# A change to a kernel

A Trainium2 kernel in raw Bass. Each change is traced through the code before it is run; then its result is given, and at the end why.

## The inputs

The reference program's inputs, by name, type and shape:

~~~text
x: float32 [3125, 256]
src: int32 [53125]
dst: int32 [53125]
L0_gnn_W: float32 [256, 256]
L0_gnn_b: float32 [256]
L0_mix_Wqkv: float32 [768, 256]
L0_mix_ln1_g: float32 [256]
L0_mix_ln1_b: float32 [256]
L0_mix_W1: float32 [256, 256]
L0_mix_b1: float32 [256]
L0_mix_W2: float32 [256, 256]
L0_mix_b2: float32 [256]
L0_mix_ln2_g: float32 [256]
L0_mix_ln2_b: float32 [256]
L0_ffn_Wr: float32 [256, 8]
L0_ffn_br: float32 [8]
L0_ffn_ln_g: float32 [8, 256]
L0_ffn_ln_b: float32 [8, 256]
L0_ffn_W1: float32 [8, 256, 1024]
L0_ffn_b1: float32 [8, 1024]
L0_ffn_W2: float32 [8, 1024, 256]
L0_ffn_b2: float32 [8, 256]
~~~

## The kernel

This version passes the check below. Parts that the changes do not touch are left out, as marked.

~~~python
from contextlib import ExitStack
import concourse.bass as bass
from concourse import mybir
ALU = mybir.AluOpType
ACT = mybir.ActivationFunctionType
AX = mybir.AxisListType
F32 = mybir.dt.float32
BF16 = mybir.dt.bfloat16
I32 = mybir.dt.int32
ds = bass.ds
P = 128
class Chain:
    def __init__(self, engine, sem, base=0):
        self.engine, self.sem, self.base, self.n = engine, sem, base, 0
    def link(self, ins):
        ins.then_inc(self.sem, 1)
        self.n += 1
        self.engine.wait_ge(self.sem, self.base + self.n)
    def count(self, ins):
        ins.then_inc(self.sem, 1)
        self.n += 1
def gps_layer(nc, x, src, dst, gnn_w, gnn_b, wqkv_t, ln1_g, ln1_b, w1_t, b1, w2_t, b2, ln2_g, ln2_b,
              wr, br, ffn_g, ffn_b, ffn_w1, ffn_b1, ffn_w2, ffn_b2, out):
    N, D = x.shape
    EDGES = src.shape[0]
    H = 8
    HD = D // H
    E, _, F = ffn_w1.shape
    EPS = 1e-5
    EPS_ATTN = 1e-6
    KC = D // P
    FC = F // P
    NT = -(-N // P)
    TAIL = N - (NT - 1) * P
    NP_ = NT * P
    HALF = NT // 2
    assert NT % 2 == 1 and KC == 2 and TAIL <= 64
    EP = 125
    EC = EDGES // EP
    CH = 85
    NCH = EC // CH
    assert EP * EC == EDGES and CH * NCH == EC
    DBITS = 12
    SC = 512
    PAD_KEY = float(NP_ << DBITS)
    ET = -(-EDGES // P)
    STEPS = ET + NT - 1
    R = 8
    GROUPS = STEPS // R
    assert STEPS % R == 0 and GROUPS > 2 * NT and GROUPS % 2 == 1 and (NP_ << DBITS) < 1 << 24 and NP_ <= 1 << DBITS
    PC = -(-STEPS // P)
    XT = -(-(2 * N) // P) + E - 1
    XT += XT % 2
    SLOTS = XT * P
    with ExitStack() as ctx:
        def sb(name, shape, dt=F32):
            return ctx.enter_context(nc.sbuf_tensor(name, shape, dt))
        def sem(name):
            return ctx.enter_context(nc.semaphore(name))
        def sems(name, n=2):
            return [sem(f"{name}{i}") for i in range(n)]
        y_table = nc.dram_tensor("y_table", [NP_, D], F32, kind="Internal").ap()
        x2_rows = nc.dram_tensor("x2_rows", [NP_, D], F32, kind="Internal").ap()
        path_dram = nc.dram_tensor("path_dram", [1, PC * P], I32, kind="Internal").ap()
        moe_in = nc.dram_tensor("moe_in", [SLOTS, D], F32, kind="Internal").ap()
        moe_out = nc.dram_tensor("moe_out", [SLOTS, D], F32, kind="Internal").ap()
# ... lines 67 to 69 left out
        def carve(arena, at, n, dt=F32):
            v = arena[:, at:at + n]
            return v if dt == F32 else v.bitcast(dt)
        LO_F, HI_F = CH * P // 2, -(-CH * NT // 2)
# ... lines 74 to 85 left out
        exp_q = [carve(arena_a, at + b * D, D) for b in range(2)]; at += 2 * D
        rel_k = [carve(arena_a, at + b * D, D) for b in range(2)]; at += 2 * D
        rel_q = [carve(arena_a, at + b * D, D) for b in range(2)]; at += 2 * D
        VW = P + 4
# ... lines 90 to 104 left out
        H_AT = E * FC * D + E * F - NT * D
# ... lines 106 to 115 left out
        for _ in range(4):
# ... lines 117 to 142 left out
        SETS = 5
# ... lines 144 to 158 left out
        mv = sb("mv", [P, NT, 2])
        rstd = sb("rstd", [P, NT])
        nw_v = sb("nw_v", [P, NT])
        nw_i = sb("nw_i", [P, NT], I32)
        nw_a = sb("nw_a", [P, NT])
# ... lines 164 to 166 left out
        stats_flat = stats[:, :, :].rearrange("p t six -> p (t six)")
        mv_flat = mv[:, :, :].rearrange("p t two -> p (t two)")
        kvbd = sb("kvbd", [P, KC, VW])
        zden = sb("zden", [P, 2, H])
        g1_col = sb("g1_col", [P, KC])
        o1_col = sb("o1_col", [P, KC])
        b1_col = sb("b1_col", [P, KC])
        wr_sb = sb("wr_sb", [P, KC, E])
        br_r = sb("br_r", [P, E])
        eg_col = sb("eg_col", [P, E * KC])
        eb_col = sb("eb_col", [P, E * KC])
        NE = NT * E
        logit = sb("logit", [P, NE])
        prob = sb("prob", [P, NE])
        hot1 = sb("hot1", [P, NE])
        hot2 = sb("hot2", [P, NE])
        rt_a = sb("rt_a", [P, NE])
        rt_b = sb("rt_b", [P, NE])
        rank_w = sb("rank_w", [P, NE])
        valid = sb("valid", [P, NE])
        c_m = sb("c_m", [P, NT])
        shift = slot_f = sb("slot_f", [P, NT])
        c_s = sb("c_s", [P, NT])
        p_1 = sb("p_1", [P, NT])
        p_2 = sb("p_2", [P, NT])
        wt_1 = sb("wt_1", [P, NT])
        wt_2 = sb("wt_2", [P, NT])
        slot_1 = sb("slot_1", [P, NT], I32)
        slot_2 = sb("slot_2", [P, NT], I32)
        e_f = sb("e_f", [P, E])
        e_cum = sb("e_cum", [P, E])
        e_base = sb("e_base", [P, E])
        e_i = sb("e_i", [P, E], I32)
        xt_iota = carve(arena_w, 6144, XT * E)[0:1]
        xt_cmp = carve(arena_w, 6144 + XT * E, XT * E)[0:1]
        xt_f = sb("xt_f", [1, XT])
        expert_of = sb("expert_of", [1, XT + 2], I32)
        const_end = sb("const_end", [1, 2])
        ps = ctx.enter_context(nc.psum_tensor("ps", [P, 8, 512], F32))
        s_edges = sem("s_edges"); s_x = sem("s_x"); s_wts = sem("s_wts"); s_reps = sem("s_reps")
        s_const = sem("s_const"); s_pool = sem("s_pool"); s_hzero = sem("s_hzero")
        s_dve0 = sem("s_dve0")
        oh_ready = sems("oh_ready"); oh_used = sems("oh_used"); s_deg = sem("s_deg")
        s_ln = sem("s_ln"); s_dinv = sem("s_dinv"); s_y = sem("s_y"); s_ytab = sem("s_ytab")
        s_sort = sem("s_sort"); s_turned = sem("s_turned")
        s_path = sem("s_path"); s_last = sem("s_last"); s_tiles = sem("s_tiles"); s_pdram = sem("s_pdram")
        s_prow = sem("s_prow")
        m_tp = sems("m_tp"); m_nT = sems("m_nT"); m_qkv = sems("m_qkv"); m_exp = sems("m_exp")
        m_phi = sems("m_phi"); m_kv = sems("m_kv"); s_vone = sem("s_vone"); s_bd = sem("s_bd")
        a_num = sems("a_num"); a_x1 = sems("a_x1"); a_tp = sems("a_tp"); a_x1T = sems("a_x1T")
        a_h = sems("a_h"); a_hT = sems("a_hT"); a_y = sems("a_y"); a_out = sems("a_out")
        s_tile = sem("s_tile"); s_xn = sem("s_xn"); s_means = sem("s_means"); a_s = sems("a_s")
        idx_ready = sem("idx_ready"); gathered = sems("gathered", 2 * R)
        hot_ready = sem("hot_ready"); summed = sem("summed"); added = sem("added")
        c_sc = sems("c_sc"); c_tp = sems("c_tp"); c_T = sems("c_T"); c_mm = sems("c_mm")
        c_x = sems("c_x"); c_n = sem("c_n"); c_fifth = sem("c_fifth"); c_w = sem("c_w"); c_x2 = sems("c_x2"); c_x2o = sems("c_x2o")
        c_xt = sems("c_xt"); c_tp2 = sems("c_tp2"); c_T2 = sems("c_T2"); c_lg = sems("c_lg")
        c_lc = sems("c_lc")
        s_zero = sem("s_zero"); s_small = sem("s_small"); s_moe0 = sem("s_moe0"); s_bias = sem("s_bias")
        in_place = sems("in_place")
        s_route = sem("s_route"); s_exp = sem("s_exp")
        s_cnt = sem("s_cnt"); s_rank = sem("s_rank"); s_slot = sem("s_slot"); s_etab = sem("s_etab")
        s_scat = sem("s_scat"); s_w1 = sem("s_w1"); s_w2 = sem("s_w2")
        x_in = sems("x_in"); x_tp = sems("x_tp"); x_T = sems("x_T"); x_h = sems("x_h", 4)
        x_g = sems("x_g", 4); x_w1 = sems("x_w1"); x_y = sems("x_y"); x_yb = sems("x_yb"); x_out = sems("x_out")
        f_x = sems("f_x", SETS); f_y = sem("f_y"); f_out = sems("f_out", SETS)
        f_1, f_2 = gathered[0:SETS], gathered[R:R + SETS]
        F1_BASE, F2_BASE = 16 * (GROUPS - GROUPS // 2), 16 * (GROUPS // 2)
        def rep(v, n):
            return v.rearrange("(a n) -> a n", a=1).broadcast_to([P, n])
        def bank(k):
            return ps[:, k, :]
        PH_ROWS = 8
        turns = []
        def node_tiles(engine, body):
            body(0, 0, 0, False)
            body(0, 1, 1, False)
            with engine.Fori(1, HALF) as i:
                body(i, 0, i * 2, False)
                body(i, 1, i * 2 + 1, False)
            body(HALF, 0, NT - 1, True)
        def staggered(engine, front, back, peel=False):
            def turn(i, tail=False):
                front(i, 1, i * 2 + 1, False)
                back(i, 0, i * 2, False)
                front(i + 1, 0, i * 2 + 2, tail)
                back(i, 1, i * 2 + 1, False)
            front(0, 0, 0, False)
            turn(0)
            with engine.Fori(1, HALF - 1 if peel else HALF) as i:
                turn(i)
            if peel:
                turn(HALF - 1, True)
            back(HALF, 0, NT - 1, True)
        def repeat(engine, n, body):
            body(0)
            with engine.Fori(1, n) as i:
                body(i)
        def step_sum(u):
            return ps[:, 4 + u // 2, (u % 2) * D:(u % 2 + 1) * D]
        def i_is_late(t):
            return not (isinstance(t, int) and t == 0)
        block = ctx.enter_context(nc.Block())
        @block.vector
        def _(dve):
            V = nc.vector
            ch = Chain(dve, s_dve0)
            def inv_sqrt(c, dst, var, eps):
                c.link(V.tensor_scalar(nw_v[:, :], var, eps, None, ALU.add))
                c.link(V.tensor_single_scalar(nw_i[:, :], nw_v[:, :].bitcast(I32), 1, ALU.logical_shift_right))
                c.link(V.tensor_scalar(dst[:, :].bitcast(I32), nw_i[:, :], -1.0, float(0x5F3759DF), ALU.mult, ALU.add))
                for _ in range(4):
                    c.link(V.tensor_tensor(nw_a[:, :], dst[:, :], dst[:, :], ALU.mult))
                    c.link(V.tensor_tensor(nw_a[:, :], nw_a[:, :], nw_v[:, :], ALU.mult))
                    c.link(V.tensor_scalar(nw_a[:, :], nw_a[:, :], -0.5, 1.5, ALU.mult, ALU.add))
                    c.link(V.tensor_tensor(dst[:, :], dst[:, :], nw_a[:, :], ALU.mult))
            V.memset(rows_s[0], PAD_KEY).then_inc(s_sort, 1)
            V.memset(kvbd[:, :, :], 0.0).then_inc(s_bd, 1)
            dve.wait_ge(s_edges, 32)
            dve.wait_ge(s_sort, 1)
            V.scalar_tensor_tensor(out=rows_s[0][0:EP, 0:EC], in0=src_i[0:EP, :], scalar=float(1 << DBITS),
                                   in1=dst_e[0:EP, :], op0=ALU.mult, op1=ALU.add).then_inc(s_sort, 1)
            n_sort = [2]
            cur = [0, 0]
            def settle():
                dve.wait_ge(s_sort, n_sort[0])
            def exchange(which, dist):
                a = (rows_s, cols_s)[which]
                s = a[cur[which]].rearrange("p (a two d) -> p a two d", two=2, d=dist)
                o = a[1 - cur[which]].rearrange("p (a two d) -> p a two d", two=2, d=dist)
                V.tensor_tensor(o[:, :, 0, :], s[:, :, 0, :], s[:, :, 1, :], ALU.min).then_inc(s_sort, 1)
                V.tensor_tensor(o[:, :, 1, :], s[:, :, 0, :], s[:, :, 1, :], ALU.max).then_inc(s_sort, 1)
                n_sort[0] += 2
                settle()
                cur[which] = 1 - cur[which]
            def negate(view):
                V.tensor_scalar(view, view, -1.0, None, ALU.mult).then_inc(s_sort, 1)
                n_sort[0] += 1
                settle()
# ... lines 306 to 319 left out
            def half_view(a, h):
                return a.rearrange("p (a two h) -> p a two h", two=2, h=h)[:, :, 1, :]
            def mid_view(a, h):
                return a.rearrange("p (a q h) -> p a q h", q=4, h=h)[:, :, 1:3, :]
# ... lines 324 to 357 left out
            V.scalar_tensor_tensor(out=shift[:, :], in0=mv[:, :, 0], scalar=-1.0, in1=rstd[:, :],
                                   op0=ALU.mult, op1=ALU.mult).then_inc(s_means, 1)
            dve.wait_ge(s_deg, 1)
            ch.link(V.tensor_copy(deg[:, :], bank(7)[:, 0:NT]))
            ch.link(V.tensor_scalar(has[:, :], deg[:, :], 0.0, None, ALU.is_gt))
            ch.link(V.tensor_scalar(deg[:, :], deg[:, :], 1.0, None, ALU.max))
            inv_sqrt(ch, deg, deg[:, :], 0.0)
            V.tensor_tensor(dinv[:, :], deg[:, :], has[:, :], ALU.mult).then_inc(s_dinv, 1)
            turn(True)
            negate(half_view(cols_s[0], 4))
# ... lines 368 to 392 left out
            V.tensor_copy(tile_i[:, :], tile_f[:, :]).then_inc(s_tiles, 1)
            dve.wait_ge(m_kv[0], HALF + 1)
            dve.wait_ge(m_kv[1], HALF)
            dve.wait_ge(s_bd, 1)
            for c in range(KC):
# ... lines 398 to 402 left out
            def group_at(g):
                dve.reg_load(tiles, path[0:1, ds(g * R, R)])
                at_tile = [dve.snap(r, min_val=0, max_val=ET - 1) for r in tiles]
                at_block = [nc.s_assert_within(
                    dve.snap(g * R + u - at_tile[u]), 0, NT - 1,
                    skip_runtime_bounds_check_because="a step moves either the tile or the block on")
                            for u in range(R)]
                return at_tile, at_block
            def make_hots(g, half):
                at_tile, at_block = group_at(g)
                for u in range(R):
                    V.tensor_scalar(hot_of[half][u], iota[:, 0:P], block_at[:, ds(at_block[u], 1)],
                                    src_f[:, ds(at_tile[u], 1)], ALU.add, ALU.is_equal).then_inc(hot_ready, 1)
            def sum_rows(g):
                at_block = group_at(g)[1]
                for u in range(R):
                    if u == 0:
                        dve.wait_ge(summed, g * R + R)
                    if u > 1 or i_is_late(g):
                        dve.wait_ge(added, g * R + (u - 1))
                    block_h = (h_all, h_odd)[u % 2][:, ds(at_block[u] * D, D)]
                    V.tensor_tensor(block_h, block_h, step_sum(u), ALU.add).then_inc(added, 1)
            def moments(c, rows, t):
                c.count(V.bn_stats(stats_flat[:, ds(t * 6, 6)], rows))
            def keep(out_, in_):
                return V.tensor_scalar(out_, in_, 1.0, None, ALU.mult)
            def means(c):
                dve.wait_ge(s_tile, c.base)
                for t in range(NT):
                    last = V.bn_aggr(mv[:, t, :], stats[:, t, :])
                c.link(last)
                inv_sqrt(c, rstd, mv[:, :, 1], EPS)
            def normed(out_, in_, t):
                return V.tensor_scalar(out_, in_, mv_flat[:, ds(t * 2, 1)], rstd[:, ds(t, 1)],
                                       ALU.subtract, ALU.mult)
            def tile_of(a, t):
                return a[:, ds(t * D, D)]
            per = 5
            base = [0]
            def pass2(i, b, t, tail):
                if i_is_late(t):
                    sum_rows(t - 1)
# ... lines 445 to 477 left out
            base_x1 = base[0]
            def ffn_front(i, b, t, tail):
                dve.wait_ge(a_tp[b], i)
                normed(work[b][1], tile_of(xn_all, t), t).then_inc(a_x1[b], 1)
            def ffn_back(i, b, t, tail):
                sum_rows(t + (NT - 1))
                c = Chain(dve, s_tile, base_x1 + t * 2)
                w2 = work[b][2]
                dve.wait_ge(a_y[b], i + 1)
                c.link(V.tensor_tensor(w2, bank(2 + b)[:, 0:D], b2_r, ALU.add))
                keep(tile_of(xn_all, t), w2).then_inc(a_out[b], 1)
                moments(c, w2, t)
                make_hots(t + (NT + 1), b)
# ... lines 491 to 501 left out
            base_x2 = base[0]
            def combine_front(i, b, t, tail):
                normed(work[b][2], tile_of(xn_all, t), t).then_inc(c_n, 1)
            def combine_back(i, b, t, tail):
                c = Chain(dve, s_tile, base_x2 + t * 3)
                w0, w1, w2 = work[b]
                dve.wait_ge(c_fifth, t + 1)
                dve.wait_ge(c_x[b], i * 16 + 16)
                c.link(V.tensor_tensor(w0, w0, bank(4 + b)[:, 0:D], ALU.max))
                c.link(V.tensor_tensor(w0, w0, rows_g[b], ALU.add))
                dve.wait_ge(c_w, t + 1)
                dve.wait_ge(c_x2o[b], 16 * i)
                V.tensor_tensor(w1, w0, w2, ALU.add).then_inc(c_x2[b], 1)
                dve.wait_ge(c_x2[b], i + 1)
                keep(tile_of(h_all, t), w1)
                moments(c, w1, t)
            staggered(dve, combine_front, combine_back)
            base[0] += NT * 3
            c = Chain(dve, s_tile, base[0])
            means(c)
            base[0] += c.n
            base_xt = base[0]
            def route_front(i, b, t, tail):
                c = Chain(dve, s_tile, base_xt + t)
                w2 = work[b][2]
                dve.wait_ge(c_tp2[b], i)
                normed(w2, tile_of(h_all, t), t).then_inc(c_xt[b], 1)
                dve.wait_ge(c_xt[b], i + 1)
                keep(tile_of(h_all, t), w2)
                moments(c, w2, t)
            def route_back(i, b, t, tail):
                dve.wait_ge(c_lg[b], i + 1)
                V.tensor_tensor(logit[:, ds(t * E, E)], bank(6 + b)[:, 0:E], br_r[:, :],
                                ALU.add).then_inc(c_lc[b], 1)
            dve.wait_ge(s_small, 7 * 16)
            staggered(dve, route_front, route_back)
            base[0] += NT
            c = Chain(dve, s_tile, base[0])
            means(c)
            base[0] += c.n
            V.scalar_tensor_tensor(out=shift[:, :], in0=mv[:, :, 0], scalar=-1.0, in1=rstd[:, :],
                                   op0=ALU.mult, op1=ALU.mult).then_inc(s_means, 1)
            def te(a):
                return a.rearrange("p (t e) -> p t e", e=E)
            def over_e(a):
                return a[:, :].unsqueeze(2).broadcast_to([P, NT, E])
            def over_t(a):
                return a[:, :].unsqueeze(1).broadcast_to([P, NT, E])
            dve.wait_ge(c_lc[0], HALF + 1)
            dve.wait_ge(c_lc[1], HALF)
            ch.link(V.tensor_reduce(c_m[:, :], te(logit[:, :]), AX.X, ALU.max))
            V.tensor_tensor(te(logit[:, :]), te(logit[:, :]), over_e(c_m), ALU.subtract).then_inc(s_route, 1)
            dve.wait_ge(s_exp, 1)
            ch.link(V.tensor_reduce(c_s[:, :], te(prob[:, :]), AX.X, ALU.add))
            ch.link(V.reciprocal(c_s[:, :], c_s[:, :]))
            ch.link(V.tensor_tensor(te(prob[:, :]), te(prob[:, :]), over_e(c_s), ALU.mult))
            dve.wait_ge(s_const, 3)
            for p_k, hot in ((p_1, hot1), (p_2, hot2)):
                ch.link(V.tensor_reduce(p_k[:, :], te(prob[:, :]), AX.X, ALU.max))
                ch.link(V.tensor_tensor(te(rt_a[:, :]), te(prob[:, :]), over_e(p_k), ALU.is_equal))
                ch.link(V.tensor_tensor(rt_a[:, :], rt_a[:, :], rank_w[:, :], ALU.mult))
                ch.link(V.tensor_reduce(c_m[:, :], te(rt_a[:, :]), AX.X, ALU.max))
                ch.link(V.tensor_tensor(te(hot[:, :]), te(rt_a[:, :]), over_e(c_m), ALU.is_equal))
                if hot is hot1:
                    ch.link(V.scalar_tensor_tensor(out=prob[:, :], in0=hot[:, :], scalar=-2.0, in1=prob[:, :],
                                                   op0=ALU.mult, op1=ALU.add))
            ch.link(V.tensor_tensor(c_s[:, :], p_1[:, :], p_2[:, :], ALU.add))
            ch.link(V.reciprocal(c_s[:, :], c_s[:, :]))
            ch.link(V.tensor_tensor(wt_1[:, :], p_1[:, :], c_s[:, :], ALU.mult))
            ch.link(V.tensor_tensor(wt_2[:, :], p_2[:, :], c_s[:, :], ALU.mult))
            ch.link(V.tensor_tensor(rt_b[:, :], hot1[:, :], hot2[:, :], ALU.add))
            V.tensor_tensor(rt_b[:, :], rt_b[:, :], valid[:, :], ALU.mult).then_inc(s_cnt, 1)
            dve.wait_ge(s_rank, 1)
            ch.link(V.tensor_copy(rt_b[:, :], bank(1)[:, 0:NE]))
            for e in range(E):
                last = V.tensor_tensor_scan(te(rt_a[:, :])[:, :, e], ones_m[:, 0:NT], te(rt_b[:, :])[:, :, e],
                                            0.0, ALU.mult, ALU.add)
            ch.link(last)
            ch.link(V.tensor_copy(e_f[:, :], te(rt_a[:, :])[:, NT - 1, :]))
            ch.link(V.tensor_tensor(rt_a[:, :], rt_a[:, :], rt_b[:, :], ALU.subtract))
            ch.link(V.tensor_scalar(e_f[:, :], e_f[:, :], float(P - 1), None, ALU.add))
# ... lines 583 to 590 left out
            for hot, slot in ((hot1, slot_1), (hot2, slot_2)):
                ch.link(V.tensor_tensor(rt_b[:, :], hot[:, :], rt_a[:, :], ALU.mult))
                ch.link(V.tensor_reduce(slot_f[:, :], te(rt_b[:, :]), AX.X, ALU.add))
                V.tensor_copy(slot[:, :], slot_f[:, :]).then_inc(s_slot, 1)
                dve.wait_ge(s_slot, 1 if hot is hot1 else 2)
            ch.link(V.tensor_tensor(xt_cmp[:, :].rearrange("p (k e) -> p k e", e=E),
# ... lines 597 to 606 left out
            def copy_w1(e, b, i):
                dve.wait_ge(x_h[2 * b + 1], i)
                keep(w1_now[b], w1_all[:, ds(e * (KC * F), KC * F)]).then_inc(x_w1[b], 1)
            def evac_x(e, b, i):
                dve.wait_ge(x_tp[b], i + 1)
                for k in range(KC):
                    V.tensor_scalar(xeT[b][:, k * P:(k + 1) * P], bank(4)[:, k * P:(k + 1) * P],
                                    eg_col[:, ds(e * KC + k, 1)], eb_col[:, ds(e * KC + k, 1)],
                                    ALU.mult, ALU.add).then_inc(x_T[b], 1)
            def bias_y(e, b, i):
                dve.wait_ge(x_y[b], i + 1)
                dve.wait_ge(x_out[b], 16 * i)
                V.tensor_tensor(yt[b], bank(6 + b)[:, 0:D], b2_all[:, ds(e * D, D)], ALU.add).then_inc(x_yb[b], 1)
            def experts(regs, at):
                dve.reg_load(regs, expert_of[0:1, ds(at, len(regs))])
                return [dve.snap(r, min_val=0, max_val=E - 1) for r in regs]
# ... lines 623 to 626 left out
            def expert_tiles(i):
                es = experts(er, i * 2)
                for b in range(2):
                    copy_w1(es[2 + b], b, i + 1)
                    evac_x(es[2 + b], b, i + 1)
                    bias_y(es[b], b, i)
# ... lines 633 to 637 left out
            for t in range(NT):
# ... lines 639 to 642 left out
                V.scalar_tensor_tensor(out=fin_x[b][0:n], in0=fin_1[b][0:n], scalar=wt_1[0:n, t:t + 1],
                                       in1=fin_x[b][0:n], op0=ALU.mult, op1=ALU.add).then_inc(s_tile, 1)
                dve.wait_ge(s_tile, base_fin + t + 1)
                dve.wait_ge(f_2[b], F2_BASE + 16 * (i + 1))
                V.scalar_tensor_tensor(out=fin_x[b][0:n], in0=fin_2[b][0:n], scalar=wt_2[0:n, t:t + 1],
                                       in1=fin_x[b][0:n], op0=ALU.mult, op1=ALU.add).then_inc(f_y, 1)
        @block.tensor
        def _(pe):
            T = nc.tensor
# ... lines 652 to 661 left out
            def turn2(dst, rows, signal):
                for k in range(KC):
                    last = T.transpose(dst[:, k * P:(k + 1) * P], rows(k), ident[:, :])
                last.then_inc(signal, 1)
            def wkv(k, o, n):
                return wqkv_sb[:, k * 3 * D + o:k * 3 * D + o + n]
            def pass1_turn(t):
                i, b = t // 2, t % 2
                pe.wait_ge(in_place[b], i + 1)
                if t:
                    pe.wait_ge(m_nT[1 - b], i + b)
                turn2(bank(1), lambda k: work[b][0][:, k * P:(k + 1) * P], m_tp[b])
# ... lines 674 to 686 left out
            def pass1_back(t):
                i, b = t // 2, t % 2
                pe.wait_ge(m_phi[b], (i + 1) * 2)
                pe.wait_ge(m_exp[b], (i + 1) * 5)
                n = TAIL if t == NT - 1 else P
                for c in range(KC):
                    last = T.matmul(bank(6 + c)[:, 0:P + 1], rel_k[b][0:n, c * P:(c + 1) * P],
                                    v_ext[b][0:n, c * VW:c * VW + P + 1], start=False, stop=(t == NT - 1),
                                    skip_group_check=True)
                last.then_inc(m_kv[b], 1)
            fronts = [0]
            def pass1(n):
                for t in range(fronts[0], min(fronts[0] + n, NT)):
                    if t == 0:
                        pass1_turn(0)
                    if t + 1 < NT:
                        pass1_turn(t + 1)
                    pass1_front(t)
                    if t:
                        pass1_back(t - 1)
                    fronts[0] = t + 1
# ... lines 708 to 710 left out
            pe.wait_ge(s_vone, 2)
            for c in range(KC):
                T.matmul(bank(6 + c)[:, 0:P + 1], zero_w[:, 0:P], zero_w[:, 0:P + 1], start=True, stop=False,
                         skip_group_check=True)
            for k, (to_cols, live, count) in enumerate(turns):
                pe.wait_ge(s_sort, count)
                for c in range(4):
                    if to_cols:
                        blk = rows_s[live][:, c * P:(c + 1) * P]
                    else:
                        blk = cols_s[live].rearrange("q (p c) -> q c p", c=4)[:, c, :]
                    last = T.transpose(bank(0)[:, c * P:(c + 1) * P], blk, ident[:, :])
                last.then_inc(s_turned, 1)
                if k:
                    pass1(1 if to_cols else 2)
            pass1(NT)
            pe.wait_ge(s_path, 1)
            T.matmul(bank(0)[:, 0:ET - 1], last_m[:, :], end_f[:, 0:ET - 1], start=True,
                     stop=True).then_inc(s_last, 1)
            pass1_back(NT - 1)
            pe.wait_ge(s_reps, 4 * 16)
            def edge_steps(turn, half):
                g = turn * 2 + half
                for u in range(R):
                    pe.wait_ge(gathered[half * R + u], 16 * (turn + 1))
                    pe.wait_ge(hot_ready, g * R + u + 1)
                    if u % 2 == 0 and i_is_late(g):
                        pe.wait_ge(added, g * R + (u + 2 - R))
                    T.matmul(step_sum(u), hot_of[half][u], rows_of[half][u], start=True,
                             stop=True).then_inc(summed, 1)
            pe.wait_ge(s_bd, 1 + 8 * KC)
            def pass2(i, b, t, tail):
                pe.wait_ge(in_place[b], i + 1 + (HALF + 1 - b))
                pe.wait_ge(a_s[b], i)
                for c in range(KC):
                    last = T.matmul(bank(b)[:, c * VW:(c + 1) * VW], exp_q[b][:, c * P:(c + 1) * P],
                                    kvbd[:, c, :], start=True, stop=True)
                last.then_inc(a_num[b], 1)
                edge_steps(i, b)
            node_tiles(pe, pass2)
            def ffn_front(i, b, t, tail):
                pe.wait_ge(a_x1[b], i + 1)
                pe.wait_ge(a_x1T[1 - b], 2 * i + 2 * b)
                turn2(bank(0), lambda k: work[b][1][:, k * P:(k + 1) * P], a_tp[b])
                pe.wait_ge(a_x1T[b], 2 * (i + 1))
                pe.wait_ge(a_hT[1 - b], 2 * i + 2 * b)
                for o in range(KC):
                    for k in range(KC):
                        last = T.matmul(bank(1)[:, o * P:(o + 1) * P], w1_sb[:, k * D + o * P:k * D + (o + 1) * P],
                                        nT[b][:, k * P:(k + 1) * P], start=(k == 0), stop=(k == KC - 1))
                last.then_inc(a_h[b], 1)
            def ffn_back(i, b, t, tail):
                pe.wait_ge(a_hT[b], 2 * (i + 1))
                pe.wait_ge(a_out[b], i)
                for k in range(KC):
                    last = T.matmul(bank(2 + b)[:, 0:D], exp_k[b][:, k * P:(k + 1) * P],
                                    w2_sb[:, k * D:(k + 1) * D], start=(k == 0), stop=(k == KC - 1))
                    if k == 0:
                        for o in range(KC):
                            T.matmul(bank(2 + b)[:, o * P:(o + 1) * P], nT[b][:, o * P:(o + 1) * P],
                                     ident[:, :], start=False, stop=False)
                last.then_inc(a_y[b], 1)
                edge_steps(i + (HALF + b), 1 - b)
            staggered(pe, ffn_front, ffn_back)
            with pe.Fori(NT, (GROUPS - 1) // 2) as i:
                edge_steps(i, 0)
                edge_steps(i, 1)
            edge_steps(GROUPS // 2, 0)
            def combine_front(i, b, t, tail):
                pe.wait_ge(c_sc[b], 2 * (i + 1))
                pe.wait_ge(c_T[b], i)
                for k in range(KC):
                    for h in (exp_k[b], exp_q[b]):
                        last = T.matmul(bank(b)[:, k * P:(k + 1) * P], h[:, k * P:(k + 1) * P], ident[:, :],
                                        start=(h is exp_k[b]), stop=(h is exp_q[b]))
                last.then_inc(c_tp[b], 1)
            def combine_back(i, b, t, tail):
                pe.wait_ge(c_T[b], i + 1)
                pe.wait_ge(c_x2[b], i)
                T.matmul(bank(4 + b)[:, 0:D], ones_m[0:1, :], gb_r[0:1, :], start=True, stop=False)
                for k in range(KC):
                    last = T.matmul(bank(4 + b)[:, 0:D], nT[b][:, k * P:(k + 1) * P],
                                    gw_sb[:, k * D:(k + 1) * D], start=False, stop=(k == KC - 1))
                last.then_inc(c_mm[b], 1)
            def route_front(i, b, t, tail):
                pe.wait_ge(c_xt[b], i + 1)
                pe.wait_ge(c_T2[b], i)
                turn2(bank(2 + b), lambda k: work[b][2][:, k * P:(k + 1) * P], c_tp2[b])
            def route_back(i, b, t, tail):
                pe.wait_ge(c_T2[b], i + 1)
                pe.wait_ge(c_lc[b], i)
                for k in range(KC):
                    last = T.matmul(bank(6 + b)[:, 0:E], exp_q[b][:, k * P:(k + 1) * P], wr_sb[:, k, :],
                                    start=(k == 0), stop=(k == KC - 1))
                last.then_inc(c_lg[b], 1)
            pe.wait_ge(added, STEPS)
            staggered(pe, combine_front, combine_back)
            pe.wait_ge(s_small, 7 * 16)
            staggered(pe, route_front, route_back)
            pe.wait_ge(s_cnt, 1)
            T.matmul(bank(0)[:, 0:NE], below[:, :], rt_b[:, :], start=True, stop=True)
            T.matmul(bank(1)[:, 0:NE], ones_m[:, :], rt_b[:, :], start=True, stop=True).then_inc(s_rank, 1)
            pe.wait_ge(s_slot, 2)
            pe.wait_ge(s_etab, 2)
            er = [pe.alloc_register(f"pe_expert{n}") for n in range(2)]
            def turn_x(b, i, seen):
                pe.wait_ge(x_in[b], 16 * (i + 1))
                pe.wait_ge(x_T[1 - b], 2 * seen)
                turn2(bank(4), lambda k: xd[b][:, k * P:(k + 1) * P], x_tp[b])
            def first(b, i):
                pe.wait_ge(x_T[b], 2 * (i + 1))
                pe.wait_ge(x_w1[b], i + 1)
                for s in range(2):
                    pe.wait_ge(x_g[2 * b + s], 4 * i)
                    for f in range(4):
                        for k in range(KC):
                            at = k * F + (4 * s + f) * P
                            last = T.matmul(bank(2 * b + s)[:, f * P:(f + 1) * P], w1_now[b][:, at:at + P],
                                            xeT[b][:, k * P:(k + 1) * P], start=(k == 0), stop=(k == KC - 1))
                    last.then_inc(x_h[2 * b + s], 1)
            def second(e, b, i):
                pe.wait_ge(x_yb[b], i)
                for k in range(FC):
                    if k % 4 == 0:
                        pe.wait_ge(x_g[2 * b + k // 4], 4 * (i + 1))
                    last = T.matmul(bank(6 + b)[:, 0:D], hidT[b][:, k * P:(k + 1) * P],
                                    w2_all[:, ds(e * (FC * D) + k * D, D)], start=(k == 0), stop=(k == FC - 1))
                last.then_inc(x_y[b], 1)
            def experts(regs, at):
                pe.reg_load(regs, expert_of[0:1, ds(at, len(regs))])
                return [pe.snap(r, min_val=0, max_val=E - 1) for r in regs]
# ... lines 842 to 845 left out
            def expert_tiles(i):
                ea, eb = experts(er, i * 2)
                first(1, i)
                turn_x(0, i + 1, i + 1)
                second(ea, 0, i)
                first(0, i + 1)
                turn_x(1, i + 1, i + 2)
                second(eb, 1, i)
# ... lines 854 to 860 left out
        def _(act):
            A = nc.scalar
            act.wait_ge(s_means, 1)
            for t in range(NT):
                xt = xn_all[:, t * D:(t + 1) * D]
                last = A.activation(xt, xt, ACT.Identity, bias=shift[:, t:t + 1], scale=rstd[:, t:t + 1])
            last.then_inc(s_ln, 1)
            act.wait_ge(s_ln, 1)
            def pass1_front(i, b, t, tail):
                act.wait_ge(m_tp[b], i)
                A.activation(work[b][0], xn_all[:, ds(t * D, D)], ACT.Copy).then_inc(in_place[b], 1)
                A.activation(y_all[:, ds(t * D, D)], xn_all[:, ds(t * D, D)], ACT.Copy,
                             scale=dinv[:, ds(t, 1)]).then_inc(s_y, 1)
                act.wait_ge(m_tp[b], i + 1)
                act.wait_ge(m_qkv[b], i)
                A.activation(nT[b], bank(1)[:, 0:D], ACT.Copy).then_inc(m_nT[b], 1)
            def pass1_back(i, b, t, tail):
                act.wait_ge(m_qkv[b], i + 1)
                act.wait_ge(m_phi[b], 2 * i)
                act.wait_ge(m_kv[b], i)
                A.activation(exp_k[b], bank(2 + b)[:, 0:D], ACT.Exp).then_inc(m_exp[b], 1)
                A.activation(rel_k[b], bank(2 + b)[:, 0:D], ACT.Relu).then_inc(m_exp[b], 1)
                A.activation(exp_q[b], bank(4 + b)[:, 0:D], ACT.Exp).then_inc(m_exp[b], 1)
                A.activation(rel_q[b], bank(4 + b)[:, 0:D], ACT.Relu).then_inc(m_exp[b], 1)
                A.activation(v_ext[b].rearrange("p (c v) -> p c v", c=KC)[:, :, 0:P],
                             bank(2 + b)[:, D:2 * D].rearrange("p (c v) -> p c v", c=KC),
                             ACT.Copy).then_inc(m_exp[b], 1)
# ... lines 888 to 892 left out
            def indices(turn, half):
                g = turn * 2 + half
                act.reg_load(tiles, path[0:1, ds(g * R, R)])
                for u in range(R):
                    t = act.snap(tiles[u], min_val=0, max_val=ET - 1)
                    if i_is_late(turn):
                        act.wait_ge(gathered[half * R + u], 16 * turn)
                    A.activation(idx_g[:, half * R + u:half * R + u + 1], dst_i[:, ds(t, 1)],
                                 ACT.Copy).then_inc(idx_ready, 1)
            indices(0, 0)
            def pass2(i, b, t, tail):
                act.wait_ge(a_num[b], i)
                act.wait_ge(m_phi[b], 2 * (HALF + (1 - b)))
                A.activation(exp_q[b], qT_all[:, ds(t * D, D)], ACT.Copy).then_inc(in_place[b], 1)
                indices(i + b, 1 - b)
            node_tiles(act, pass2)
            def ffn(i, b, t, tail):
                act.wait_ge(a_tp[b], i + 1)
                act.wait_ge(a_y[b], i)
                for k in range(KC):
                    A.activation(nT[b][:, k * P:(k + 1) * P], bank(0)[:, k * P:(k + 1) * P], ACT.Identity,
                                 bias=o1_col[:, k:k + 1], scale=g1_col[:, k:k + 1]).then_inc(a_x1T[b], 1)
                act.wait_ge(a_h[b], i + 1)
                for o in range(KC):
                    A.activation(exp_k[b][:, o * P:(o + 1) * P], bank(1)[:, o * P:(o + 1) * P], ACT.Gelu,
                                 bias=b1_col[:, o:o + 1]).then_inc(a_hT[b], 1)
                indices(i + (HALF + 1), b)
            act.wait_ge(s_small, 7 * 16)
            node_tiles(act, ffn)
            for g in range(2 * NT + 1, GROUPS):
                indices(g // 2, g % 2)
            act.wait_ge(added, STEPS)
            def combine_front(i, b, t, tail):
                act.wait_ge(c_tp[b], i)
                for h, to in ((h_all, exp_k[b]), (h_odd, exp_q[b])):
                    A.activation(to, h[:, ds(t * D, D)], ACT.Copy, scale=dinv[:, ds(t, 1)]).then_inc(c_sc[b], 1)
            def fifth(b, count):
                act.wait_ge(c_mm[b], count)
                A.activation(work[b][0], bank(4 + b)[:, 0:D], ACT.Copy, scale=0.2).then_inc(c_fifth, 1)
            def combine_back(i, b, t, tail):
                act.wait_ge(c_tp[b], i + 1)
                A.activation(nT[b], bank(b)[:, 0:D], ACT.Copy).then_inc(c_T[b], 1)
                if i_is_late(t):
                    fifth(1 - b, i + b)
            def route_in(i, b, t, tail):
                act.wait_ge(c_tp2[b], i + 1)
                act.wait_ge(c_lg[b], i)
                A.activation(exp_q[b], bank(2 + b)[:, 0:D], ACT.Copy).then_inc(c_T2[b], 1)
            staggered(act, combine_front, combine_back)
            fifth(0, HALF + 1)
            node_tiles(act, route_in)
            act.wait_ge(s_means, 2)
            for t in range(NT):
                h = h_all[:, t * D:(t + 1) * D]
                A.activation(h, h, ACT.Identity, bias=shift[:, t:t + 1], scale=rstd[:, t:t + 1]).then_inc(s_xn, 1)
            act.wait_ge(s_route, 1)
            A.activation(prob[:, :], logit[:, :], ACT.Exp).then_inc(s_exp, 1)
            act.wait_ge(s_etab, 2)
            act.wait_ge(s_bias, 32)
            er = [act.alloc_register(f"act_expert{n}") for n in range(2)]
            def gelu(e, b, i):
                act.wait_ge(x_y[b], i)
                for s in range(2):
                    act.wait_ge(x_h[2 * b + s], i + 1)
                    for f in range(4):
                        c = 4 * s + f
                        A.activation(hidT[b][:, c * P:(c + 1) * P], bank(2 * b + s)[:, f * P:(f + 1) * P],
                                     ACT.Gelu, bias=b1_all[:, ds(e * FC + c, 1)]).then_inc(x_g[2 * b + s], 1)
            def expert_tiles(i):
                act.reg_load(er, expert_of[0:1, ds(i * 2, 2)])
                for b in range(2):
                    gelu(act.snap(er[b], min_val=0, max_val=E - 1), b, i)
            repeat(act, XT // 2, expert_tiles)
        @block.gpsimd
        def _(pool):
            G = nc.gpsimd
            ch = Chain(pool, s_pool)
            G.memset(xn_all[:, (NT - 1) * D:NT * D], 0.0).then_inc(s_hzero, 1)
            G.memset(zero_w, 0.0).then_inc(s_zero, 1)
# ... lines 972 to 1003 left out
            for t in range(NT):
# ... lines 1005 to 1007 left out
                pool.wait_ge(m_exp[b], i * 5 + 3)
                G.tensor_scalar(exp_q[b], exp_q[b], 1.0, None, ALU.min).then_inc(s_pool, 1)
                pool.wait_ge(s_pool, ch.n + 1)
                G.tensor_tensor(rel_k[b], exp_k[b], rel_k[b], ALU.add).then_inc(m_phi[b], 1)
                pool.wait_ge(m_exp[b], i * 5 + 4)
                pool.wait_ge(s_pool, ch.n + 2)
                G.tensor_tensor(qT_all[:, t * D:(t + 1) * D], exp_q[b], rel_q[b], ALU.add).then_inc(m_phi[b], 1)
                ch.n += 2
            pool.wait_ge(s_ytab, 32)
# ... lines 1017 to 1023 left out
            def gathers(turn, half):
                g = turn * 2 + half
                for u in range(R):
                    pool.wait_ge(idx_ready, g * R + u + 1)
                    if i_is_late(turn):
                        pool.wait_ge(summed, g * R + (u + 1 - 2 * R))
                    pool.reg_add(bound, zero_reg, NP_ - 1)
                    at = half * R + u
                    G.indirect_dma_start(out=rows_of[half][u], out_offset=None, in_=y_table,
                                         in_offset=bass.IndirectOffsetOnAxis(ap=idx_g[:, at:at + 1], axis=0),
                                         bounds_check=bound, oob_is_err=True).then_inc(gathered[at], 16)
            def two_groups(i):
                gathers(i, 0)
                gathers(i, 1)
            repeat(pool, GROUPS // 2, two_groups)
            gathers(GROUPS // 2, 0)
            def combine(i, b, t, tail):
                w2 = work[b][2]
                pool.wait_ge(c_n, t + 1)
                G.tensor_tensor(w2, w2, ln2g_r, ALU.mult).then_inc(s_pool, 1)
                pool.wait_ge(s_pool, t + (ch.n + 1))
                G.tensor_tensor(w2, w2, ln2b_r, ALU.add).then_inc(c_w, 1)
            node_tiles(pool, combine)
            pool.wait_ge(s_slot, 2)
            pool.wait_ge(s_xn, NT)
            for t in range(NT):
                n = TAIL if t == NT - 1 else P
# ... lines 1051 to 1068 left out
        def _(sp):
# ... lines 1070 to 1081 left out
            with nc.allow_non_contiguous_dma(reason="a few columns"):
                sp.dma_start(g1_col[:, :], ln1_g.rearrange("(k p) -> p k", p=P)).then_inc(s_small, 16)
                sp.dma_start(o1_col[:, :], ln1_b.rearrange("(k p) -> p k", p=P)).then_inc(s_small, 16)
                sp.dma_start(b1_col[:, :], b1.rearrange("(k p) -> p k", p=P)).then_inc(s_small, 16)
                sp.dma_start(eg_col[:, :], ffn_g.rearrange("e (k p) -> p (e k)", p=P)).then_inc(s_small, 16)
                sp.dma_start(eb_col[:, :], ffn_b.rearrange("e (k p) -> p (e k)", p=P)).then_inc(s_small, 16)
            sp.dma_start(wr_sb[:, :, :], wr.rearrange("(k p) e -> p k e", p=P)).then_inc(s_small, 16)
            sp.dma_start(br_r[:, :], rep(br, E)).then_inc(s_small, 16)
            sp.wait_ge(s_zero, 1)
            sp.dma_start(moe_in.rearrange("(p s) d -> p s d", p=P),
                         zero_w.unsqueeze(1).broadcast_to([P, XT, D])).then_inc(s_moe0, 16)
            for t0, t1 in ((0, 2 * NT // 3), (2 * NT // 3, NT)):
                sp.wait_ge(s_y, t1)
# ... lines 1095 to 1098 left out
                sp.dma_start(path_dram.rearrange("a (c p) -> p (a c)", p=P), tile_i[:, :]).then_inc(s_pdram, 16)
            sp.wait_ge(s_pdram, 16)
            sp.dma_start(path[:, :], path_dram).then_inc(s_prow, 16)
            def load_x(i, b, t, tail):
                n = TAIL if tail else P
                sp.wait_ge(c_x2[b], i)
                sp.dma_start(rows_g[b][0:n], x[ds(t * P, n), :]).then_inc(c_x[b], 16)
            def store_x2(i, b, t, tail):
                sp.wait_ge(c_x2[b], i + 1)
                sp.dma_start(x2_rows[ds(t * P, P), :], work[b][1]).then_inc(c_x2o[b], 16)
            sp.wait_ge(added, STEPS)
            staggered(sp, load_x, store_x2, peel=True)
            sp.wait_ge(c_n, NT)
            sp.dma_start(w2_all.rearrange("p (e k d) -> p e k d", e=E, k=FC),
                         ffn_w2.rearrange("e (k p) d -> p e k d", p=P)).then_inc(s_w2, 16)
            sp.wait_ge(c_lc[0], HALF + 1)
            sp.wait_ge(c_lc[1], HALF)
            sp.dma_start(w1_all.rearrange("p (e k f) -> p e k f", e=E, k=KC),
                         ffn_w1.rearrange("e (k p) f -> p e k f", p=P)).then_inc(s_w1, 16)
            sp.wait_ge(c_x2o[0], 16 * (HALF + 1))
            sp.wait_ge(c_x2o[1], 16 * HALF)
            sp.dma_start(b2_all, ffn_b2.rearrange("(a e) d -> a (e d)", a=1).broadcast_to([P, E * D])).then_inc(s_bias, 16)
            with nc.allow_non_contiguous_dma(reason="a few columns"):
                sp.dma_start(b1_all, ffn_b1.rearrange("e (k p) -> p (e k)", p=P)).then_inc(s_bias, 16)
            sp.wait_ge(s_scat, 2 * NT * 16)
            def load_xd(b, i):
                sp.wait_ge(x_tp[b], i)
                sp.dma_start(xd[b], moe_in[ds((i * 2 + b) * P, P), :]).then_inc(x_in[b], 16)
            def store_y(b, i):
                sp.wait_ge(x_yb[b], i + 1)
                sp.dma_start(moe_out[ds((i * 2 + b) * P, P), :], yt[b]).then_inc(x_out[b], 16)
            load_xd(0, 0)
            load_xd(1, 0)
            load_xd(0, 1)
            def expert_tiles(i):
                load_xd(1, i + 1)
                store_y(0, i)
                load_xd(0, i + 2)
                store_y(1, i)
# ... lines 1138 to 1146 left out
            def load_f(t):
                n = TAIL if t == NT - 1 else P
                b, i = t % SETS, t // SETS
                if i:
                    sp.wait_ge(f_out[b], 16 * i)
                sp.dma_start(fin_x[b][0:n], x2_rows[t * P:t * P + n, :]).then_inc(f_x[b], 16)
            AHEAD = SETS - 2
# ... lines 1154 to 1164 left out
_INS = ["x", "src", "dst", "L0_gnn_W", "L0_gnn_b", "L0_mix_Wqkv", "L0_mix_ln1_g", "L0_mix_ln1_b", "L0_mix_W1",
        "L0_mix_b1", "L0_mix_W2", "L0_mix_b2", "L0_mix_ln2_g", "L0_mix_ln2_b", "L0_ffn_Wr", "L0_ffn_br",
        "L0_ffn_ln_g", "L0_ffn_ln_b", "L0_ffn_W1", "L0_ffn_b1", "L0_ffn_W2", "L0_ffn_b2"]
_TRANSPOSED = {"L0_mix_Wqkv", "L0_mix_W1", "L0_mix_W2"}
def kernel(**inputs):
# ... lines 1170 to 1175 left out
    for name in _INS:
# ... lines 1177 to 1179 left out
        args.append(nc.dram_tensor(f"in_{name}", a.shape, _mybir.dt.from_np(a.dtype), kind="ExternalInput").ap())
    out = nc.dram_tensor("out_x", inputs["x"].shape, _mybir.dt.float32, kind="ExternalOutput").ap()
# ... lines 1182 to 1185 left out
~~~

## The check

Each version is built for the chip and then run in the instruction-level simulator with its race detector on. The run must end, and the outputs must be finite and agree with the reference within bounds. A version can fail by a data race, a semaphore race, a deadlock, NaN or inf, wrong values, a read of memory that it has not written, or a refusal by the build. The simulator fills memory that was never written with NaN and refuses most reads of bytes that still belong to an earlier tile. The race detector takes semaphore waits and drains, with what follows from them, as order. Queue order serves between TensorE's matmuls and transposes, except in the row-tile case below; on another engine it does not order a compute instruction's write after an earlier compute instruction's read, whatever the distance. It also counts as data races, when nothing orders them, two engines on one PSUM bank and 32-partition quadrant, reads included; two matmuls from different row tiles of one tiling mode into one bank and quadrant; and two Pool instructions in which different Q7 cores both read or both write the same 16 partitions, the cores being counted from each operand's start partition. A wait on an engine's compute instruction covers its earlier compute instructions. Most reads of SBUF or PSUM bytes last written under another tensor's name are refused, padding included.

## Change 1, to the kernel above

~~~diff
--- before.py
+++ after.py
@@ -185,7 +185,8 @@
         rank_w = sb("rank_w", [P, NE])
         valid = sb("valid", [P, NE])
         c_m = sb("c_m", [P, NT])
-        shift = slot_f = sb("slot_f", [P, NT])
+        slot_f = sb("slot_f", [P, NT])
+        shift = slot_f
         c_s = sb("c_s", [P, NT])
         p_1 = sb("p_1", [P, NT])
         p_2 = sb("p_2", [P, NT])
@@ -220,8 +221,8 @@
         hot_ready = sem("hot_ready"); summed = sem("summed"); added = sem("added")
         c_sc = sems("c_sc"); c_tp = sems("c_tp"); c_T = sems("c_T"); c_mm = sems("c_mm")
         c_x = sems("c_x"); c_n = sem("c_n"); c_fifth = sem("c_fifth"); c_w = sem("c_w"); c_x2 = sems("c_x2"); c_x2o = sems("c_x2o")
-        c_xt = sems("c_xt"); c_tp2 = sems("c_tp2"); c_T2 = sems("c_T2"); c_lg = sems("c_lg")
-        c_lc = sems("c_lc")
+        c_xt = sems("c_xt"); c_tp2 = sems("c_tp2"); c_T2 = sems("c_T2"); c_lg = sem("c_lg")
+        c_lc = sem("c_lc")
         s_zero = sem("s_zero"); s_small = sem("s_small"); s_moe0 = sem("s_moe0"); s_bias = sem("s_bias")
         in_place = sems("in_place")
         s_route = sem("s_route"); s_exp = sem("s_exp")
@@ -275,7 +276,7 @@
                 c.link(V.tensor_scalar(nw_v[:, :], var, eps, None, ALU.add))
                 c.link(V.tensor_single_scalar(nw_i[:, :], nw_v[:, :].bitcast(I32), 1, ALU.logical_shift_right))
                 c.link(V.tensor_scalar(dst[:, :].bitcast(I32), nw_i[:, :], -1.0, float(0x5F3759DF), ALU.mult, ALU.add))
-                for _ in range(4):
+                for _ in range(3):
                     c.link(V.tensor_tensor(nw_a[:, :], dst[:, :], dst[:, :], ALU.mult))
                     c.link(V.tensor_tensor(nw_a[:, :], nw_a[:, :], nw_v[:, :], ALU.mult))
                     c.link(V.tensor_scalar(nw_a[:, :], nw_a[:, :], -0.5, 1.5, ALU.mult, ALU.add))
@@ -521,7 +522,7 @@
             means(c)
             base[0] += c.n
             base_xt = base[0]
-            def route_front(i, b, t, tail):
+            def route_in(i, b, t, tail):
                 c = Chain(dve, s_tile, base_xt + t)
                 w2 = work[b][2]
                 dve.wait_ge(c_tp2[b], i)
@@ -529,28 +530,26 @@
                 dve.wait_ge(c_xt[b], i + 1)
                 keep(tile_of(h_all, t), w2)
                 moments(c, w2, t)
-            def route_back(i, b, t, tail):
-                dve.wait_ge(c_lg[b], i + 1)
-                V.tensor_tensor(logit[:, ds(t * E, E)], bank(6 + b)[:, 0:E], br_r[:, :],
-                                ALU.add).then_inc(c_lc[b], 1)
-            dve.wait_ge(s_small, 7 * 16)
-            staggered(dve, route_front, route_back)
+            node_tiles(dve, route_in)
             base[0] += NT
-            c = Chain(dve, s_tile, base[0])
-            means(c)
-            base[0] += c.n
-            V.scalar_tensor_tensor(out=shift[:, :], in0=mv[:, :, 0], scalar=-1.0, in1=rstd[:, :],
-                                   op0=ALU.mult, op1=ALU.mult).then_inc(s_means, 1)
             def te(a):
                 return a.rearrange("p (t e) -> p t e", e=E)
             def over_e(a):
                 return a[:, :].unsqueeze(2).broadcast_to([P, NT, E])
             def over_t(a):
                 return a[:, :].unsqueeze(1).broadcast_to([P, NT, E])
-            dve.wait_ge(c_lc[0], HALF + 1)
-            dve.wait_ge(c_lc[1], HALF)
+            dve.wait_ge(s_small, 7 * 16)
+            dve.wait_ge(c_lg, NT)
+            V.tensor_tensor(te(logit[:, :]), te(bank(6)[:, 0:NE]),
+                            br_r[:, :].unsqueeze(1).broadcast_to([P, NT, E]), ALU.add).then_inc(c_lc, 1)
+            dve.wait_ge(c_lc, 1)
             ch.link(V.tensor_reduce(c_m[:, :], te(logit[:, :]), AX.X, ALU.max))
             V.tensor_tensor(te(logit[:, :]), te(logit[:, :]), over_e(c_m), ALU.subtract).then_inc(s_route, 1)
+            c = Chain(dve, s_tile, base[0])
+            means(c)
+            base[0] += c.n
+            V.scalar_tensor_tensor(out=nw_v[:, :], in0=mv[:, :, 0], scalar=-1.0, in1=rstd[:, :],
+                                   op0=ALU.mult, op1=ALU.mult).then_inc(s_means, 1)
             dve.wait_ge(s_exp, 1)
             ch.link(V.tensor_reduce(c_s[:, :], te(prob[:, :]), AX.X, ALU.add))
             ch.link(V.reciprocal(c_s[:, :], c_s[:, :]))
@@ -723,10 +722,10 @@
                 last.then_inc(s_turned, 1)
                 if k:
                     pass1(1 if to_cols else 2)
-            pass1(NT)
             pe.wait_ge(s_path, 1)
             T.matmul(bank(0)[:, 0:ET - 1], last_m[:, :], end_f[:, 0:ET - 1], start=True,
                      stop=True).then_inc(s_last, 1)
+            pass1(NT)
             pass1_back(NT - 1)
             pe.wait_ge(s_reps, 4 * 16)
             def edge_steps(turn, half):
@@ -798,11 +797,10 @@
                 turn2(bank(2 + b), lambda k: work[b][2][:, k * P:(k + 1) * P], c_tp2[b])
             def route_back(i, b, t, tail):
                 pe.wait_ge(c_T2[b], i + 1)
-                pe.wait_ge(c_lc[b], i)
                 for k in range(KC):
-                    last = T.matmul(bank(6 + b)[:, 0:E], exp_q[b][:, k * P:(k + 1) * P], wr_sb[:, k, :],
+                    last = T.matmul(bank(6)[:, ds(t * E, E)], exp_q[b][:, k * P:(k + 1) * P], wr_sb[:, k, :],
                                     start=(k == 0), stop=(k == KC - 1))
-                last.then_inc(c_lg[b], 1)
+                last.then_inc(c_lg, 1)
             pe.wait_ge(added, STEPS)
             staggered(pe, combine_front, combine_back)
             pe.wait_ge(s_small, 7 * 16)
@@ -936,17 +934,18 @@
                     fifth(1 - b, i + b)
             def route_in(i, b, t, tail):
                 act.wait_ge(c_tp2[b], i + 1)
-                act.wait_ge(c_lg[b], i)
+                if i_is_late(i):
+                    act.wait_ge(c_lg, t - 1)
                 A.activation(exp_q[b], bank(2 + b)[:, 0:D], ACT.Copy).then_inc(c_T2[b], 1)
             staggered(act, combine_front, combine_back)
             fifth(0, HALF + 1)
             node_tiles(act, route_in)
+            act.wait_ge(s_route, 1)
+            A.activation(prob[:, :], logit[:, :], ACT.Exp).then_inc(s_exp, 1)
             act.wait_ge(s_means, 2)
             for t in range(NT):
                 h = h_all[:, t * D:(t + 1) * D]
-                A.activation(h, h, ACT.Identity, bias=shift[:, t:t + 1], scale=rstd[:, t:t + 1]).then_inc(s_xn, 1)
-            act.wait_ge(s_route, 1)
-            A.activation(prob[:, :], logit[:, :], ACT.Exp).then_inc(s_exp, 1)
+                A.activation(h, h, ACT.Identity, bias=nw_v[:, t:t + 1], scale=rstd[:, t:t + 1]).then_inc(s_xn, 1)
             act.wait_ge(s_etab, 2)
             act.wait_ge(s_bias, 32)
             er = [act.alloc_register(f"act_expert{n}") for n in range(2)]
@@ -1111,8 +1110,7 @@
             sp.wait_ge(c_n, NT)
             sp.dma_start(w2_all.rearrange("p (e k d) -> p e k d", e=E, k=FC),
                          ffn_w2.rearrange("e (k p) d -> p e k d", p=P)).then_inc(s_w2, 16)
-            sp.wait_ge(c_lc[0], HALF + 1)
-            sp.wait_ge(c_lc[1], HALF)
+            sp.wait_ge(c_lg, NT)
             sp.dma_start(w1_all.rearrange("p (e k f) -> p e k f", e=E, k=KC),
                          ffn_w1.rearrange("e (k p) f -> p e k f", p=P)).then_inc(s_w1, 16)
             sp.wait_ge(c_x2o[0], 16 * (HALF + 1))
~~~

### Trace

1. The hunks, in order.
 - `slot_f` and `shift` become two lines that name one tensor.
 - `c_lg` and `c_lc` become single semaphores.
 - `inv_sqrt` runs 3 Newton rounds, not 4.
 - DVE routing: `route_back` goes and `node_tiles(dve, route_in)` takes its place. One add over `bank(6)[:, 0:NE]` follows. `means` moves below `s_route`, and the negated product goes to `nw_v`.
 - PE: the `last_m` matmul into bank 0 moves ahead of `pass1(NT)`.
 - PE `route_back`: it loses the `c_lc` wait and writes `bank(6)[:, ds(t * E, E)]`.
 - ACT `route_in`: it waits `c_lg` at `t - 1`. The Exp moves ahead of the `h_all` loop, whose bias is now `nw_v`.
 - SP: the load of `w1_all` waits `c_lg` at NT in place of two `c_lc` waits.

2. Names. Every printed use of `c_lg` and `c_lc` is unindexed after the change: DVE, PE, ACT and SP. `shift` is still written before `s_means` reaches 1 and read by the first ACT loop, so the alias alters nothing.

3. Newton rounds. The seed's relative error is about 0.034. Each round takes e to about 1.5e²: 1.8e-3, then 4.7e-6, then below fp32 resolution. Three rounds are enough.

4. Do the logits survive in one bank? Tile t writes columns tE to tE+E-1 with `start=(k == 0)`. The Trainium skill's PSUM page says `first_mm` clears bits over the whole bank and quadrants, but not data. The k=0 and k=1 matmuls of one tile are adjacent and no other group is open in bank 6, since `route_front` goes to banks 2 and 3. Tile 0's finished sums therefore stay when tile 1 starts. NE columns already fit one bank in `bank(0)[:, 0:NE]`.

5. Who else touches bank 6? `step_sum` used banks 4 to 7, but PE passes `pe.wait_ge(added, STEPS)` first, so the DVE reads are finished. The combine stage uses banks 0, 1, 4 and 5. The one DVE read follows `dve.wait_ge(c_lg, NT)`, when all NT groups are complete. The removed `c_lc` wait guarded reuse of a logit region, and no region is reused now. The add has one PSUM input and an SBUF output, which is legal.

6. The ACT wait. ACT at tile t overwrites `exp_q[b]`, last read by PE `route_back(t-2)`. In `staggered`, backs issue in order 0, 1, 2 and so on, so back t-2 makes `c_lg` = t-1.
 - Trips t=0 and t=1 have i=0 and skip the wait.
 - t=2 waits for 1.
 - t=5 waits for 4.
 - t=NT-1 waits for NT-2.
 Each value is exactly what the reuse needs.

7. Can the pipeline lock? PE order is front 0, front 1, back 0, front 2, back 1. ACT tile 2 needs back 0, which needs only ACT tile 0. DVE tile 2 needs `c_tp2[0]` at 1, from front 0. PE front 2 needs `c_xt[0]` at 2 and `c_T2[0]` at 1. No cycle appears, and the final `c_lg` is NT.

8. The softmax and normalisation swap. DVE adds the logits, waits `c_lc`, reduces, subtracts into `logit` with `s_route`, computes `means`, raises `s_means`, then waits `s_exp`. ACT waits `s_route`, does Exp, then waits `s_means` at 2. Neither side waits backwards.
 `c_m` is overwritten only after `s_exp`, which follows the subtract.
 `nw_v` is last read inside linked `inv_sqrt` steps, and no printed later line writes it. `slot_f` may be written while ACT still reads the bias, but the bias is now in another tensor.

9. Moved PE matmul. It waits `s_path`. Printed pass 1 evacuations read banks 1, 2+b and 4+b, and PE's `pass1_back` writes 6 and 7, so the DVE read of bank 0 meets no printed PE write. `pass1_front`, the lines that raise `s_path` and the steps after it are left out, so a buffer shared with the path steps cannot be excluded here. `pass1(NT)` still precedes `pass1_back(NT - 1)`.

10. The SP wait: what did the removed `c_lc` waits cover? In the old DVE order, the last tile's `route_front` ran `normed`, `keep(tile_of(h_all, t), w2)` and `moments(c, w2, t)`, and only later did `route_back` raise `c_lc`. So `c_lc` at HALF+1 and HALF covered the last reads of `work[b][2]` on DVE.
 The new `c_lg` = NT comes from PE back NT-1, reached from `c_T2`, then `c_tp2`, then `c_xt[0]`. That increment is attached to `normed(w2, ...)` alone. The `keep` and `bn_stats` of tile NT-1 come after it, and both read `work[0][2]`. Nothing on the path to `c_lg` = NT includes them.
 Tile NT-2 is safe, because its `keep` and `bn_stats` precede the last `normed` on DVE.

11. Does SP then write `work[0][2]`? After the new wait SP loads `w1_all`, waits `c_x2o`, then loads `b2_all` and `b1_all`. The carves of `work`, `w1_all` and `b2_all` are left out.
 The printed waits give a strong hint. `c_x2o` counts stores whose source is `work[b][1]`, so holding the bias loads for it points to those loads landing on the `work` buffers. FC is 8 by the `range(2)` and `range(4)` loops, so F is 1024. KC = 2 gives D = 256. `b2_all` spans E*D columns, while the six work tiles would take 6*256 = 1536, so for E of 6 or more it would be larger than all of them. If it reaches `work[0][2]`, the bias DMA and the DVE `bn_stats` read are unordered. The `c_x2o` waits close only the store from `work[b][1]`, long before routing ended.

12. Could another wait order them? Between the `c_lg` wait and the bias loads SP has only the `c_x2o` waits, and no `s_tile`, `s_means` or `s_xn` wait. Timing gives distance, but the race detector takes only semaphores and drains. A real overlap would therefore be reported on any schedule.

13. Weighing. Bank 6, the ACT wait, the normalisation swap and the Newton count all close. The open place is SP's weaker wait: it drops the cover over DVE's last two reads of `work[0][2]`, and the loads behind it appear to reuse those buffers. The layout is not printed, so this is likely and not certain. The forecast is a data race between a weight or bias load and the last tile's `keep` or `bn_stats`. If the regions are disjoint, the version passes, its riskiest access being that load closed by `sp.wait_ge(c_lg, NT)`.

Verdict before the run: it fails with a data race (chance of passing: 42 in 100).

### Result

The version passed the check.

## Why change 1 passed

A near version failed with a data race:

~~~text
RaceCondition: Single-core race (core 0)
WRITE(slot_f) without proper synchronization with prior op READ(slot_f) which is Activation instruction #917, but this WRITE is only synchronized with Activation instructions through #916.
Prior Instruction I-9374 : ACT Activation wait:S[s_means]>=2 out=[dt.float32@arena_b_set+18176:[[24576, 128], [1, 256]]] in=[dt.float32@arena_b_set+18176:[[24576, 128], [1, 256]], dt.float32@slot_f_set:[[25, 128], [1, 1]], dt.float32@rstd_set:[[25, 128], [1, 1]], 0] func=ActivationFunctionType.Identity  update:S[s_xn]++1
[cut]
~~~

From that version to this one:

~~~diff
--- before.py
+++ after.py
@@ -186,5 +186,6 @@
         valid = sb("valid", [P, NE])
         c_m = sb("c_m", [P, NT])
-        shift = slot_f = sb("slot_f", [P, NT])
+        slot_f = sb("slot_f", [P, NT])
+        shift = slot_f
         c_s = sb("c_s", [P, NT])
         p_1 = sb("p_1", [P, NT])
@@ -548,5 +549,5 @@
             means(c)
             base[0] += c.n
-            V.scalar_tensor_tensor(out=shift[:, :], in0=mv[:, :, 0], scalar=-1.0, in1=rstd[:, :],
+            V.scalar_tensor_tensor(out=nw_v[:, :], in0=mv[:, :, 0], scalar=-1.0, in1=rstd[:, :],
                                    op0=ALU.mult, op1=ALU.mult).then_inc(s_means, 1)
             dve.wait_ge(s_exp, 1)
@@ -945,5 +946,5 @@
             for t in range(NT):
                 h = h_all[:, t * D:(t + 1) * D]
-                A.activation(h, h, ACT.Identity, bias=shift[:, t:t + 1], scale=rstd[:, t:t + 1]).then_inc(s_xn, 1)
+                A.activation(h, h, ACT.Identity, bias=nw_v[:, t:t + 1], scale=rstd[:, t:t + 1]).then_inc(s_xn, 1)
             act.wait_ge(s_etab, 2)
             act.wait_ge(s_bias, 32)
~~~

The easiest break is the bias of ACT's `h_all` loop. The change issues `A.activation(prob[:, :], logit[:, :], ACT.Exp).then_inc(s_exp, 1)` before that loop, so DVE's `dve.wait_ge(s_exp, 1)` no longer covers the loop's bias reads. In the kernel before the change, Exp followed the loop, and the same wait covered them.

The near version kept the bias in `shift`, which is the same tensor as `slot_f`. The message names the read, instruction #917, an Identity that waits `S[s_means]>=2` and takes `slot_f` element 0. The write is synchronized only through #916, likely the Exp. The writing instruction is cut from the message; it is likely `V.tensor_reduce(slot_f[:, :], te(rt_b[:, :]), AX.X, ALU.add)`.

Here the product goes to `out=nw_v[:, :]` and ACT reads `bias=nw_v[:, t:t + 1]`. The last `inv_sqrt` steps that use `nw_v` are linked before that write. `s_means` orders the write before ACT, and no printed later line writes `nw_v`, so the bias has no printed later writer to race with. The rule, that only semaphore waits and drains give order across engines, comes from the check; the Trainium skill's overview also says engines synchronize only through semaphores.

On a chip. No chip run of this version is shown, and a pass in the simulator leaves that open.

The trace in hindsight. Step 11, carried into step 13, went wrong. Step 10 is right that `c_lg` at NT covers the last `normed` and not the `keep` and `moments` after it. Step 11 then assumed that a load behind that wait lands on `work[0][2]`. Its printed evidence is `sp.wait_ge(c_x2o[0], 16 * (HALF + 1))`, which guards the stores from `work[b][1]`, a different tile, and a size comparison, which places nothing. That comparison is also off at its edge: for E of 6, `b2_all` has 6*256 = 1536 columns, equal to the six work tiles and not larger. No printed line places `b2_all`, `b1_all` or `w1_all` on `work[0][2]`, so the printed code gave a suspicion and no fault, yet it decided the verdict. The clean run makes disjoint regions likely.

The place that mattered was closed in step 8: "`slot_f` may be written while ACT still reads the bias, but the bias is now in another tensor". Step 13 did not name it as the riskiest access. The other counts hold: the `t - 1` waits, the adjacent matmul pairs per tile, and the Newton errors.

To carry over. When an engine's signalling instruction is moved ahead of other work on that engine, list the reads that the old signal covered, and check that no buffer among them is rewritten behind that wait unless another wait or an explicit drain covers those reads, following aliases such as `shift = slot_f`. Where a weakened wait guards a load into SBUF against earlier reads, it is a data race finding only where the code shows that the guarded write reaches the uncovered bytes.
